# A change to a kernel

A Trainium2 kernel in raw Bass for eight cores. Each change is traced through the code before it is run; then its result is given, and at the end why.

## The inputs

The reference program's inputs, by name, type and shape, before any split over the cores:

~~~text
dense_ctx: float32 [2048, 16]
ids: int32 [2048, 32]
tbl_0: float32 [12500, 256]
tbl_1: float32 [1000, 256]
tbl_2: float32 [1250, 256]
tbl_3: float32 [12500, 256]
tbl_4: float32 [1250, 256]
tbl_5: float32 [1250, 256]
tbl_6: float32 [1000, 256]
tbl_7: float32 [12500, 256]
tbl_8: float32 [12500, 256]
tbl_9: float32 [1250, 256]
tbl_10: float32 [1250, 256]
tbl_11: float32 [1250, 256]
tbl_12: float32 [1250, 256]
tbl_13: float32 [1250, 256]
tbl_14: float32 [1250, 256]
tbl_15: float32 [1250, 256]
tbl_16: float32 [1250, 256]
tbl_17: float32 [12500, 256]
tbl_18: float32 [1000, 256]
tbl_19: float32 [1250, 256]
tbl_20: float32 [12500, 256]
tbl_21: float32 [12500, 256]
tbl_22: float32 [1250, 256]
tbl_23: float32 [1000, 256]
tbl_24: float32 [1000, 256]
tbl_25: float32 [1000, 256]
tbl_26: float32 [1250, 256]
tbl_27: float32 [1250, 256]
tbl_28: float32 [1000, 256]
tbl_29: float32 [1250, 256]
tbl_30: float32 [1250, 256]
tbl_31: float32 [1000, 256]
W_top1: float32 [512, 512]
b_top1: float32 [512]
W_top2: float32 [512, 256]
b_top2: float32 [256]
W_top3: float32 [256, 1]
~~~

## The kernel

This version passes the check below.

~~~python
from contextlib import ExitStack
import concourse.bass as bass
from concourse import mybir
P = 128
F32 = mybir.dt.float32
F32R = mybir.dt.float32r
I32 = mybir.dt.int32
U32 = mybir.dt.uint32
ALU = mybir.AluOpType
ACT = mybir.ActivationFunctionType
CORES = 8
N_FEAT = 32
DEPTH = 256
HALVES = DEPTH // P
N_DENSE = 16
TILES = 2
ROWS = TILES * P
LOOKED = (1, 6, 18, 23, 24, 25)
N_LOOK = len(LOOKED)
GATHERED = tuple(f for f in range(N_FEAT) if f not in LOOKED)
F = len(GATHERED)
SLOTS = GATHERED + LOOKED
ROW_TILES = 8
CHUNKS = 2 * N_LOOK
CHUNK_TILES = ROW_TILES // 2
GATHERS = ROWS * F // P
UNITS = GATHERS // 2
UNIT = 2 * P
LAST_UNIT = UNITS - 1
SPLIT_FROM = 2
SPLIT_CHUNK = 2 * SPLIT_FROM
PART_RING = 3
assert UNITS * UNIT == ROWS * F
X_RING = 28
PACE = 320
ONEHOT_RING = 4
STAGES_KEPT = 4
QUAD = P // N_FEAT
Q = P // QUAD
QUADS = TILES * Q
GROUP = 4
GROUPS = QUADS // GROUP
TILE_GROUPS = Q // GROUP
K_TILES = 4
B = 8
BLOCKS = ((8, 0), (16, 0), (24, 0), (24, 16))
SQUARES = (8, 24)
EARLY_BLOCKS, LATE_BLOCKS = (1, 2), (0, 3)
T_COLUMNS = (slice(16, 24), slice(24, 32), slice(0, 16))
T_PIECES = len(T_COLUMNS)
WARM_FIRST, WARM_IDS, WARM_LAST = 28, 8, 8
TABLE_AT = (0, 1, 3, 5, 7, 9)
LOOK_AT = {TABLE_AT[n]: (2 * n, 2 * n + 1) for n in range(N_LOOK)}
DOTS_FROM = TABLE_AT[-1]
SPLIT_AT = {TABLE_AT[n - 2]: (2 * n, 2 * n + 1) for n in range(SPLIT_FROM, N_LOOK)}
QUADS_A_STEP = 5
def quads_until(step):
    if step < DOTS_FROM:
        return 0
    whole = UNIT * min(step, UNITS) // F // QUAD
    return whole if step >= UNITS else min(whole, QUADS_A_STEP * (step - DOTS_FROM + 1))
def groups_until(step):
    return quads_until(step) // GROUP
FIRST_DONE = next(step for step in range(UNITS) if quads_until(step) >= Q)
STAGES = (None, None, "turn", "layer1a", "layer1b", "layer2", "layer3")
FIRST_TILE_AT = {FIRST_DONE + k: what for k, what in enumerate(STAGES)}
LAYER1_PARTS = {"layer1a": (0, 1), "layer1b": (2, 3)}
def by_dve(u):
    if u <= DOTS_FROM:
        return u % 2 == 0
    if FIRST_DONE < u <= FIRST_DONE + 2:
        return False
    return u % 2 == 0 and u != LAST_UNIT
def copied_by_dve(u):
    return sum(by_dve(v) or v == LAST_UNIT for v in range(u))
def copied_by_act(u):
    return sum(not by_dve(v) for v in range(u))
HALF_QUADS = (UNIT * LAST_UNIT + P) // F // QUAD
def unit_spans(u, at=0, end=UNIT):
    spans = []
    while at < end:
        row, slot = divmod(UNIT * u + at, F)
        left = end - at
        if slot or left < F:
            piece = (at, row, 1, slot, min(F - slot, left))
        else:
            piece = (at, row, left // F, 0, F)
        spans.append(piece)
        at += piece[2] * piece[4]
    return spans
def row_places():
    return [(q // Q, Q * j + q % Q) for q in range(QUADS) for j in range(QUAD)]
def operand_rows():
    def row(a, b):
        i, m = sorted((SLOTS[a], SLOTS[b]))
        return i * (2 * N_FEAT - i - 1) // 2 + (m - i - 1)
    n_pairs = N_FEAT * (N_FEAT - 1) // 2
    rows = []
    for m0, i0 in BLOCKS:
        for m in range(m0, m0 + B):
            for i in range(i0, i0 + 2 * B):
                if m == i:
                    rows.append(n_pairs + B * SQUARES.index(m0) + m - m0)
                elif m0 <= i < m:
                    rows.append(row(i - B, m - B))
                else:
                    rows.append(row(i, m))
    assert sorted(rows) == list(range(n_pairs + N_DENSE))
    return rows
def build(nc, ids, ids_looked, joined, tables, dense, w1, b1, w2, b2, w3, y):
    H1, H2 = w1.shape[2], w2.shape[2]
    M1, M2 = H1 // P, H2 // P
    TABLE_P = tables[0].shape[0]
    TABLE_SPLIT = TABLE_P // 16 * 16
    with ExitStack() as ctx:
        def sb(name, shape, dt=F32):
            return ctx.enter_context(nc.sbuf_tensor(name, shape, dt))
        def ps(name, shape):
            return ctx.enter_context(nc.psum_tensor(name, shape, F32))
        def sem(name):
            return ctx.enter_context(nc.semaphore(name))
        ids_sb = sb("ids_sb", [P, 2, GATHERS], I32)
        rows_sb = sb("rows_sb", [P, GATHERS], U32)
        X = sb("X", [P, X_RING, DEPTH])
        pace = sb("pace", [P, PACE])
        XT = sb("XT", [P, HALVES, ROWS, N_FEAT])
        ids_row = XT[0:1, 0, 0:N_LOOK * ROWS // N_FEAT, :].bitcast(I32).rearrange("p b f -> p (b f)").rearrange("p (n r) -> p n r", n=N_LOOK)
        ids_f32 = sb("ids_f32", [1, N_LOOK, ROWS], F32R)
        ones = sb("ones", [1, P], F32R)
        ones_f32 = sb("ones_f32", [1, P])
        row_of = sb("row_of", [P, ROW_TILES])
        stage = [sb(f"stage{k}", [P, ROW_TILES, DEPTH]) for k in range(STAGES_KEPT)]
        def chunk_of(q):
            n, c = divmod(q, 2)
            return stage[n % STAGES_KEPT][0:TABLE_P, CHUNK_TILES * c:CHUNK_TILES * (c + 1), :]
        onehot = [sb(f"onehot{k}", [P, CHUNK_TILES, ROWS], F32R) for k in range(ONEHOT_RING)]
        part_hi = [sb(f"part_hi{k}", [P, CHUNK_TILES, DEPTH], F32R) for k in range(PART_RING)]
        part_lo = [sb(f"part_lo{k}", [P, CHUNK_TILES, DEPTH], F32R) for k in range(PART_RING)]
        Z = sb("Z", [P, N_FEAT, Q])
        T = sb("T", [P, 2, N_FEAT, N_FEAT // 2])
        TT = sb("TT", [P, K_TILES, P])
        h1 = sb("h1", [P, M1, P])
        h2 = sb("h2", [P, M2, P])
        y_sb = sb("y_sb", [1, TILES, P])
        dense_sb = sb("dense_sb", [P, TILES, N_DENSE])
        w1_sb = sb("w1_sb", [P, K_TILES, H1])
        w2_sb = sb("w2_sb", [P, M1, H2])
        w3_sb = sb("w3_sb", [P, M2])
        b1_sb = sb("b1_sb", [P, M1])
        b2_sb = sb("b2_sb", [P, M2])
        ident = sb("ident", [P, P])
        below = sb("below", [P, B, B])
        xt_ps = [ps(f"xt_ps{k}", [P, HALVES, UNIT]) for k in range(2)]
        dots_ps = [ps(f"dots_ps{k}", [P, GROUP, P]) for k in range(2)]
        def turned_rows(u, h):
            return xt_ps[u % 2][:, h, :]
        def last_rows(e, h):
            if e == 0:
                return xt_ps[LAST_UNIT % 2][:, h, 0:P]
            return (xt_ps[1 - LAST_UNIT % 2][:, 0, 0:P], banks[0][:, 0, :])[h]
        banks = [ps(f"bank{k}", [P, 4, P]) for k in range(4)]
        look_ps = [[banks[h][:, 2 * k:2 * k + 2, :].rearrange("p a b -> p (a b)") for h in range(HALVES)] for k in range(2)]
        PAIR_TILES = CHUNK_TILES // 2
        x_ps = [banks[2 + b][:, :, :].rearrange("p (r a) d -> p r (a d)", r=PAIR_TILES) for b in range(2)]
        turn_banks = [banks[0:3], [xt_ps[0][:, :, :].rearrange("p h (k b) -> p (h k) b", b=P),
                                   dots_ps[0],
                                   xt_ps[1][:, :, :].rearrange("p h (k b) -> p (h k) b", b=P)]]
        TURNED_AT = {EARLY_BLOCKS[0]: (0, 0), EARLY_BLOCKS[1]: (1, 0), LATE_BLOCKS[0]: (2, 0), LATE_BLOCKS[1]: (2, 1)}
        H2_BANK = (0, 1)
        Y_BANK = 2
        WARM_BANK = 3
        ids_ps = [dots_ps[n // 2 % 2][:, 2 * (n % 2):2 * (n % 2) + 2, :].rearrange("p a b -> p (a b)") for n in range(N_LOOK)]
        ID_PAIRS = (N_LOOK + 1) // 2
        ids_landed = sem("ids_landed")
        ids_row_landed = sem("ids_row_landed")
        ids_f32_ready = sem("ids_f32_ready")
        ones_ready = sem("ones_ready")
        ids_spread = sem("ids_spread")
        table_landed = [sem(f"table_landed{n}") for n in range(N_LOOK)]
        dense_landed = sem("dense_landed")
        w1_landed = sem("w1_landed")
        w2_landed = sem("w2_landed")
        small_landed = sem("small_landed")
        gathered = [sem(f"gathered{g}") for g in range(GATHERS)]
        paced = sem("paced")
        rows_ready = sem("rows_ready")
        row_of_ready = sem("row_of_ready")
        onehot_ready = sem("onehot_ready")
        looked_up = sem("looked_up")
        hi_ready = sem("hi_ready")
        x_staged = sem("x_staged")
        lo_ready = sem("lo_ready")
        looked_stored = sem("looked_stored")
        ident_zeroed = sem("ident_zeroed")
        ident_ready = sem("ident_ready")
        below_ready = sem("below_ready")
        turned = sem("turned")
        xt_by_dve = sem("xt_by_dve")
        xt_by_act = sem("xt_by_act")
        dots_done = sem("dots_done")
        z_by_dve = sem("z_by_dve")
        z_by_act = sem("z_by_act")
        z_turned = sem("z_turned")
        squares_set = sem("squares_set")
        t_ready = sem("t_ready")
        c_turned = sem("c_turned")
        tt_by_dve = sem("tt_by_dve")
        tt_by_act = sem("tt_by_act")
        h1_summed = sem("h1_summed")
        h1_by_act = sem("h1_by_act")
        h1_by_dve = sem("h1_by_dve")
        h2_summed = sem("h2_summed")
        h2_by_act = sem("h2_by_act")
        h2_by_dve = sem("h2_by_dve")
        y_summed = sem("y_summed")
        y_ready = sem("y_ready")
        y_stored = sem("y_stored")
        block = ctx.enter_context(nc.Block())
        @block.sync
        def _(sp):
            def load_table(n):
                if n >= STAGES_KEPT:
                    assert n - STAGES_KEPT < SPLIT_FROM
                    sp.wait_ge(looked_up, 2 * HALVES * (n - STAGES_KEPT + 1))
                for rows in (slice(0, TABLE_SPLIT), slice(TABLE_SPLIT, TABLE_P)):
                    sp.dma_start(stage[n % STAGES_KEPT][rows, :, :], tables[n][rows, :, :]).then_inc(table_landed[n], 16)
            sp.dma_start(ids_sb[:, :, :], ids).then_inc(ids_landed, 16)
            sp.dma_start(ids_row[:, :, :], ids_looked).then_inc(ids_row_landed, 16)
            for n in range(N_LOOK):
                load_table(n)
            sp.dma_start(dense_sb[:, :, :], dense).then_inc(dense_landed, 16)
            sp.dma_start(w1_sb[:, :, :], w1).then_inc(w1_landed, 16)
            sp.dma_start(w2_sb[:, :, :], w2).then_inc(w2_landed, 16)
            sp.dma_start(b1_sb[:, :], b1).then_inc(small_landed, 16)
            sp.dma_start(b2_sb[:, :], b2).then_inc(small_landed, 16)
            sp.dma_start(w3_sb[:, :], w3).then_inc(small_landed, 16)
            sp.wait_ge(y_ready, TILES)
            sp.dma_start(y, y_sb[:, :, :].rearrange("o t b -> o (t b)")).then_inc(y_stored, 16)
            sp.wait_ge(y_stored, 16)
        @block.gpsimd
        def _(pool):
            pool.iota(row_of[:, :], pattern=[[1, ROW_TILES]], base=0, channel_multiplier=ROW_TILES,
                      allow_small_or_imprecise_dtypes=True).then_inc(row_of_ready, 1)
            pool.memset(ones_f32[:, :], 1.0).then_inc(ones_ready, 1)
            pool.memset(ident[:, :], 0.0).then_inc(ident_zeroed, 1)
            pool.wait_ge(ident_zeroed, 1)
            pool.affine_select(out=ident[:, :], in_=ident[:, :], compare_op=ALU.not_equal, fill=1.0,
                               base=0, pattern=[[-1, P]], channel_multiplier=1).then_inc(ident_ready, 1)
            pool.memset(below[:, :, :], 1.0).then_inc(below_ready, 1)
            pool.wait_ge(below_ready, 1)
            pool.affine_select(out=below[:, :, :], in_=below[:, :, :], compare_op=ALU.is_gt, fill=0.0, base=0,
                               pattern=[[1, B], [-1, B]], channel_multiplier=0).then_inc(below_ready, 1)
            pool.wait_ge(rows_ready, 1)
            for g in range(GATHERS):
                if g > 0:
                    if g >= X_RING and g % 2 == 0:
                        pool.wait_ge(turned, (g - X_RING) // 2 + 1)
                    pool.memset(pace[:, :], 0.0).then_inc(paced, 1)
                    pool.wait_ge(paced, g)
                pool.indirect_dma_start(
                    X[:, g % X_RING, :], None, joined, bass.IndirectOffsetOnAxis(rows_sb[:, g:g + 1], 0)
                ).then_inc(gathered[g], 16)
        @block.tensor
        def _(pe):
            def wait_copied(u):
                if copied_by_dve(u):
                    pe.wait_ge(xt_by_dve, copied_by_dve(u))
                if copied_by_act(u):
                    pe.wait_ge(xt_by_act, copied_by_act(u))
            def turn_unit(u):
                if u >= 2:
                    wait_copied(u - 1)
                for e in range(2):
                    g = 2 * u + e
                    pe.wait_ge(gathered[g], 16)
                    for h in range(HALVES):
                        last = pe.transpose(turned_rows(u, h)[:, e * P:(e + 1) * P], X[:, g % X_RING, h * P:(h + 1) * P],
                                            ident[:, :])
                last.then_inc(turned, 1)
            def turn_half(e):
                if e == 0:
                    wait_copied(LAST_UNIT - 1)
                else:
                    wait_copied(LAST_UNIT)
                    pe.wait_ge(y_ready, 1)
                g = 2 * LAST_UNIT + e
                pe.wait_ge(gathered[g], 16)
                for h in range(HALVES):
                    last = pe.transpose(last_rows(e, h), X[:, g % X_RING, h * P:(h + 1) * P], ident[:, :])
                last.then_inc(turned, 1)
            def keep_warm(turns):
                for _ in range(turns):
                    pe.transpose(banks[WARM_BANK][:, 0, :], ident[:, :], ident[:, :])
            def spread_ids(pair):
                if pair >= 2:
                    pe.wait_ge(onehot_ready, 4 * (pair - 1))
                tables_left = min(2, N_LOOK - 2 * pair)
                pe.matmul(dots_ps[pair % 2][:, 0:2 * tables_left, :].rearrange("p a b -> p (a b)"), ones[:, :],
                          ids_f32[:, 2 * pair:2 * pair + tables_left, :].rearrange("p n b -> p (n b)"),
                          start=True, stop=True).then_inc(ids_spread, 1)
            def look_up(q):
                n, c = divmod(q, 2)
                if c == 0:
                    pe.wait_ge(table_landed[n], 32)
                pe.wait_ge(onehot_ready, q + 1)
                if n < SPLIT_FROM:
                    for h in range(HALVES):
                        if c == 0 and n > 0:
                            pe.wait_ge(looked_stored, HALVES * (n - 1) + h + 1)
                        for r in range(CHUNK_TILES):
                            last = pe.matmul(look_ps[n % 2][h], chunk_of(q)[:, r, h * P:(h + 1) * P],
                                             onehot[q % ONEHOT_RING][0:TABLE_P, r, :].bitcast(F32),
                                             start=(c == 0 and r == 0), stop=(c == 1 and r == CHUNK_TILES - 1))
                        last.then_inc(looked_up, 1)
                    return
                at = q - SPLIT_CHUNK
                for part, ready, count in ((part_hi, hi_ready, at + 1), (part_lo, lo_ready, 2 * at + 2)):
                    pe.wait_ge(ready, count)
                    for h in range(HALVES):
                        if c == 0 and part is part_hi:
                            pe.wait_ge(looked_stored, HALVES * (n - 1) + h + 1)
                        for r in range(CHUNK_TILES):
                            last = pe.matmul(look_ps[n % 2][h], part[q % PART_RING][0:TABLE_P, r, h * P:(h + 1) * P],
                                             onehot[q % ONEHOT_RING][0:TABLE_P, r, :],
                                             start=(c == 0 and part is part_hi and r == 0),
                                             stop=(c == 1 and part is part_lo and r == CHUNK_TILES - 1))
                        if part is part_lo:
                            last.then_inc(looked_up, 1)
            def dots(first, end):
                for q in range(first, end):
                    g, place = divmod(q, GROUP)
                    if q == 0:
                        pe.wait_ge(looked_stored, HALVES * N_LOOK)
                    if g >= 2 and place == 0:
                        pe.wait_ge(z_by_dve, g - 1)
                        pe.wait_ge(z_by_act, g - 1)
                    for h in range(HALVES):
                        rows = XT[:, h, QUAD * q:QUAD * (q + 1), :].rearrange("p b f -> p (b f)")
                        last = pe.matmul(dots_ps[g % 2][:, place, :], rows, rows,
                                         start=(h == 0), stop=(h == HALVES - 1))
                    if place == GROUP - 1:
                        last.then_inc(dots_done, 1)
            def turn_c(t, blocks):
                if t > 0:
                    pe.wait_ge(y_ready, t)
                for k in blocks:
                    bank, place = TURNED_AT[k]
                    m0, i0 = BLOCKS[k]
                    if k in EARLY_BLOCKS:
                        pe.wait_ge(z_turned, T_PIECES * t + EARLY_BLOCKS.index(k) + 1)
                    else:
                        pe.wait_ge(t_ready, t + 1)
                    pe.transpose(turn_banks[t][bank][:, place, :], T[:, i0 // (2 * B), m0:m0 + B, :].rearrange("p m i -> p (m i)"),
                                 ident[:, :]).then_inc(c_turned, 1)
            def layer1(t, m, blocks):
                for k in blocks:
                    if k in EARLY_BLOCKS:
                        pe.wait_ge(tt_by_act, len(EARLY_BLOCKS) * t + EARLY_BLOCKS.index(k) + 1)
                    else:
                        pe.wait_ge(tt_by_dve, t + 1)
                    last = pe.matmul(banks[m][:, m, :], w1_sb[:, k, m * P:(m + 1) * P], TT[:, k, :],
                                     start=(k == EARLY_BLOCKS[0]), stop=(k == LATE_BLOCKS[-1]))
                if LATE_BLOCKS[-1] in blocks:
                    last.then_inc(h1_summed, 1)
            def layer2(t):
                for k in range(M1):
                    if k == 0:
                        pe.wait_ge(h1_by_dve, M1 // 2 * t + 1)
                    pe.wait_ge((h1_by_act, h1_by_dve)[k % 2], M1 // 2 * t + k // 2 + 1)
                    for m in range(M2):
                        last = pe.matmul(banks[H2_BANK[m]][:, m, :], w2_sb[:, k, m * P:(m + 1) * P], h1[:, k, :],
                                         start=(k == 0), stop=(k == M1 - 1))
                        if k == M1 - 1:
                            last.then_inc(h2_summed, 1)
            def layer3(t):
                for k in range(M2):
                    pe.wait_ge((h2_by_act, h2_by_dve)[k], t + 1)
                    last = pe.matmul(banks[Y_BANK][0:1, 3, :], w3_sb[:, k:k + 1], h2[:, k, :],
                                     start=(k == 0), stop=(k == M2 - 1))
                last.then_inc(y_summed, 1)
            pe.wait_ge(ident_ready, 1)
            keep_warm(WARM_FIRST)
            pe.wait_ge(ids_f32_ready, 2)
            for pair in range(2):
                spread_ids(pair)
            keep_warm(WARM_IDS)
            for step in range(UNITS):
                for q in LOOK_AT.get(step, ()):
                    look_up(q)
                    if q % 4 == 3 and q // 4 + 2 < ID_PAIRS:
                        spread_ids(q // 4 + 2)
                if step != LAST_UNIT:
                    turn_unit(step)
                else:
                    turn_half(0)
                if quads_until(step) > quads_until(step - 1):
                    wait_copied(step)
                    dots(quads_until(step - 1), quads_until(step))
                what = FIRST_TILE_AT.get(step)
                if what == "turn":
                    turn_c(0, EARLY_BLOCKS + LATE_BLOCKS)
                if what == "layer1a":
                    pe.wait_ge(w1_landed, 16)
                    pe.wait_ge(w2_landed, 16)
                    pe.wait_ge(small_landed, 48)
                for m in LAYER1_PARTS.get(what, ()):
                    layer1(0, m, EARLY_BLOCKS + LATE_BLOCKS)
                if what == "layer2":
                    layer2(0)
                if what == "layer3":
                    layer3(0)
            pe.wait_ge(xt_by_dve, copied_by_dve(LAST_UNIT) + 1)
            dots(quads_until(UNITS - 1), HALF_QUADS)
            turn_half(1)
            pe.wait_ge(xt_by_dve, copied_by_dve(LAST_UNIT) + 2)
            pe.wait_ge(xt_by_act, copied_by_act(UNITS))
            dots(HALF_QUADS, QUADS)
            keep_warm(WARM_LAST)
            turn_c(TILES - 1, EARLY_BLOCKS)
            for k in EARLY_BLOCKS:
                for m in range(M1):
                    layer1(TILES - 1, m, (k,))
                    if k == EARLY_BLOCKS[1] and m == 0:
                        turn_c(TILES - 1, LATE_BLOCKS)
            for m in range(M1):
                layer1(TILES - 1, m, LATE_BLOCKS)
            layer2(TILES - 1)
            layer3(TILES - 1)
        def copy_turned(engine_copy, u):
            for at, row, rows, slot, slots in unit_spans(u):
                done = engine_copy(XT[:, :, row:row + rows, slot:slot + slots],
                                   xt_ps[u % 2][:, :, at:at + rows * slots].rearrange("p h (b f) -> p h b f", f=slots))
            return done
        def copy_last_turned(engine_copy, e, h):
            for at, row, rows, slot, slots in unit_spans(LAST_UNIT, e * P, (e + 1) * P):
                done = engine_copy(XT[:, h, row:row + rows, slot:slot + slots],
                                   last_rows(e, h)[:, at - e * P:at - e * P + rows * slots].rearrange("p (b f) -> p b f", f=slots))
            return done
        def copy_dots(engine_copy, g, samples):
            first = GROUP * g % Q
            for j in samples:
                own = slice(N_FEAT * j, N_FEAT * (j + 1))
                done = engine_copy(Z[own, :, first:first + GROUP].rearrange("p m q -> p q m"), dots_ps[g % 2][own, :, own])
            return done
        @block.vector
        def _(dve):
            def make_onehot(q):
                n, c = divmod(q, 2)
                if c == 0:
                    dve.wait_ge(ids_spread, n // 2 + 1)
                if q >= ONEHOT_RING:
                    dve.wait_ge(looked_up, HALVES * (q - ONEHOT_RING + 1))
                rows = row_of[0:TABLE_P, CHUNK_TILES * c:CHUNK_TILES * (c + 1)].rearrange("p (r o) -> p r o", o=1)
                each = ids_ps[n][0:TABLE_P, :].rearrange("p (o b) -> p o b", o=1)
                shape = [TABLE_P, CHUNK_TILES, ROWS]
                dve.tensor_tensor(onehot[q % ONEHOT_RING][0:TABLE_P, :, :], each.broadcast_to(shape), rows.broadcast_to(shape),
                                  ALU.is_equal).then_inc(onehot_ready, 1)
            def make_lo(q):
                at = q - SPLIT_CHUNK
                if at >= PART_RING:
                    dve.wait_ge(looked_up, HALVES * (q - PART_RING + 1))
                dve.wait_ge(hi_ready, at + 1)
                for b in range(2):
                    tiles = slice(PAIR_TILES * b, PAIR_TILES * (b + 1))
                    dve.wait_ge(x_staged, 2 * at + b + 1)
                    dve.tensor_tensor(part_lo[q % PART_RING][0:TABLE_P, tiles, :], x_ps[b][0:TABLE_P],
                                      part_hi[q % PART_RING][0:TABLE_P, tiles, :].bitcast(F32),
                                      ALU.subtract).then_inc(lo_ready, 1)
            def group_dots(g):
                dve.wait_ge(dots_done, g + 1)
                copy_dots(dve.tensor_copy, g, range(0, QUAD // 2)).then_inc(z_by_dve, 1)
            def turn_z(t):
                dve.wait_ge(z_by_dve, TILE_GROUPS * (t + 1))
                dve.wait_ge(z_by_act, TILE_GROUPS * (t + 1))
                if t > 0:
                    dve.wait_ge(c_turned, K_TILES * t)
                for columns in T_COLUMNS:
                    dve.transpose(T[:, :, columns, :].rearrange("p c m i -> p m c i"), Z[:, columns, :]).then_inc(z_turned, 1)
                if t == 0:
                    dve.wait_ge(below_ready, 2)
                    dve.wait_ge(dense_landed, 16)
                dve.wait_ge(z_turned, T_PIECES * (t + 1))
                def square(m):
                    return T[:, m // (2 * B), m:m + B, m % (2 * B):m % (2 * B) + B]
                for m in SQUARES:
                    done = dve.copy_predicated(square(m), below[:, :, :].bitcast(U32), square(m - B))
                done.then_inc(squares_set, 1)
                dve.wait_ge(squares_set, t + 1)
                for s, m in enumerate(SQUARES):
                    half = T[:, m // (2 * B), :, :].rearrange("p m i -> p (m i)")
                    at = m * 2 * B + m % (2 * B)
                    diagonal = half[:, at:at + (B - 1) * (2 * B + 1) + 1:2 * B + 1]
                    done = dve.tensor_copy(diagonal, dense_sb[:, t, B * s:B * s + B])
                done.then_inc(t_ready, 1)
            def operand(t):
                dve.wait_ge(c_turned, K_TILES * (t + 1))
                dve.tensor_copy(TT[:, 0:K_TILES:3, :], turn_banks[t][2][:, 0:2, :]).then_inc(tt_by_dve, 1)
            def relu1(t, m):
                dve.wait_ge(h1_summed, M1 * t + m + 1)
                dve.tensor_scalar(h1[:, m, :], banks[m][:, m, :], b1_sb[:, m:m + 1], 0.0,
                                  ALU.add, ALU.max).then_inc(h1_by_dve, 1)
            def relu2(t):
                m = 1
                dve.wait_ge(h2_summed, M2 * t + m + 1)
                dve.tensor_scalar(h2[:, m, :], banks[H2_BANK[m]][:, m, :], b2_sb[:, m:m + 1], 0.0,
                                  ALU.add, ALU.max).then_inc(h2_by_dve, 1)
            dve.wait_ge(ids_landed, 16)
            dve.tensor_tensor(rows_sb[:, :], ids_sb[:, 0, :], ids_sb[:, 1, :], ALU.add).then_inc(rows_ready, 1)
            dve.wait_ge(row_of_ready, 1)
            for q in range(ONEHOT_RING):
                make_onehot(q)
            for step in range(UNITS):
                if by_dve(step):
                    dve.wait_ge(turned, step + 1)
                    copy_turned(dve.tensor_copy, step).then_inc(xt_by_dve, 1)
                if step == LAST_UNIT:
                    dve.wait_ge(turned, UNITS)
                    for h in range(HALVES):
                        done = copy_last_turned(dve.tensor_copy, 0, h)
                    done.then_inc(xt_by_dve, 1)
                for q in LOOK_AT.get(step, ()):
                    if q + ONEHOT_RING < CHUNKS:
                        make_onehot(q + ONEHOT_RING)
                for q in SPLIT_AT.get(step, ()):
                    make_lo(q)
                for g in range(groups_until(step - 1), groups_until(step)):
                    group_dots(g)
                    if g == TILE_GROUPS - 1:
                        turn_z(0)
                what = FIRST_TILE_AT.get(step)
                if what == "turn":
                    operand(0)
                if what == "layer1a":
                    dve.wait_ge(small_landed, 48)
                for m in LAYER1_PARTS.get(what, ()):
                    if m % 2 == 1:
                        relu1(0, m)
                if what == "layer2":
                    relu2(0)
            dve.wait_ge(turned, UNITS + 1)
            copy_last_turned(dve.tensor_copy, 1, 0).then_inc(xt_by_dve, 1)
            for g in range(groups_until(UNITS - 1), GROUPS):
                group_dots(g)
            turn_z(TILES - 1)
            operand(TILES - 1)
            for m in range(1, M1, 2):
                relu1(TILES - 1, m)
            relu2(TILES - 1)
        @block.scalar
        def _(act):
            def copy(dst, src):
                return act.activation(dst, src, ACT.Copy)
            def make_hi(q):
                at = q - SPLIT_CHUNK
                act.wait_ge(table_landed[q // 2], 32)
                if at >= PART_RING:
                    act.wait_ge(looked_up, HALVES * (q - PART_RING + 1))
                copy(part_hi[q % PART_RING][0:TABLE_P], chunk_of(q)).then_inc(hi_ready, 1)
                for b in range(2):
                    if at > 0:
                        act.wait_ge(lo_ready, 2 * (at - 1) + b + 1)
                    copy(x_ps[b][0:TABLE_P], chunk_of(q)[:, PAIR_TILES * b:PAIR_TILES * (b + 1), :]).then_inc(x_staged, 1)
            def store_looked(n):
                for h in range(HALVES):
                    act.wait_ge(looked_up, HALVES * (2 * n + 1) + h + 1)
                    copy(XT[:, h, :, F + n], look_ps[n % 2][h]).then_inc(looked_stored, 1)
            def group_dots(g):
                act.wait_ge(dots_done, g + 1)
                if g == TILE_GROUPS:
                    act.wait_ge(z_turned, T_PIECES)
                copy_dots(copy, g, range(QUAD // 2, QUAD)).then_inc(z_by_act, 1)
            def operand(t):
                for e, k in enumerate(EARLY_BLOCKS):
                    act.wait_ge(c_turned, K_TILES * t + e + 1)
                    copy(TT[:, k, :], turn_banks[t][e][:, 0, :]).then_inc(tt_by_act, 1)
            def relu1(t, m):
                act.wait_ge(h1_summed, M1 * t + m + 1)
                act.activation(h1[:, m, :], banks[m][:, m, :], ACT.Relu,
                               bias=b1_sb[:, m:m + 1]).then_inc(h1_by_act, 1)
            def relu2(t):
                m = 0
                act.wait_ge(h2_summed, M2 * t + m + 1)
                act.activation(h2[:, m, :], banks[H2_BANK[m]][:, m, :], ACT.Relu,
                               bias=b2_sb[:, m:m + 1]).then_inc(h2_by_act, 1)
            def out(t):
                act.wait_ge(y_summed, t + 1)
                copy(y_sb[:, t, :], banks[Y_BANK][0:1, 3, :]).then_inc(y_ready, 1)
            act.wait_ge(ones_ready, 1)
            copy(ones[:, :], ones_f32[:, :]).then_inc(ids_f32_ready, 1)
            act.wait_ge(ids_row_landed, 16)
            copy(ids_f32[:, :, :], ids_row[:, :, :]).then_inc(ids_f32_ready, 1)
            for step in range(UNITS):
                for q in LOOK_AT.get(step, ()):
                    if q % 2 == 1:
                        store_looked(q // 2)
                if step != LAST_UNIT and not by_dve(step):
                    act.wait_ge(turned, step + 1)
                    copy_turned(copy, step).then_inc(xt_by_act, 1)
                for q in SPLIT_AT.get(step, ()):
                    make_hi(q)
                for g in range(groups_until(step - 1), groups_until(step)):
                    group_dots(g)
                what = FIRST_TILE_AT.get(step)
                if what == "turn":
                    operand(0)
                if what == "layer1a":
                    act.wait_ge(small_landed, 48)
                for m in LAYER1_PARTS.get(what, ()):
                    if m % 2 == 0:
                        relu1(0, m)
                if what == "layer2":
                    relu2(0)
                if what == "layer3":
                    out(0)
            act.wait_ge(turned, UNITS + 1)
            copy_last_turned(copy, 1, 1).then_inc(xt_by_act, 1)
            for g in range(groups_until(UNITS - 1), GROUPS):
                group_dots(g)
            operand(TILES - 1)
            for m in range(0, M1, 2):
                relu1(TILES - 1, m)
            relu2(TILES - 1)
            out(TILES - 1)
def kernel(**inputs):
    import numpy as np
    import concourse.bacc as bacc
    from concourse.bass_utils import run_bass_kernel_spmd
    nc = bacc.Bacc("TRN2", target_bir_lowering=False, num_devices=1)
    per_core = [{} for _ in range(CORES)]
    def given(name, parts):
        parts = [np.ascontiguousarray(a) for a in parts]
        for arrays, a in zip(per_core, parts):
            arrays[name] = a
        return nc.dram_tensor(name, parts[0].shape, mybir.dt.from_np(parts[0].dtype), kind="ExternalInput").ap()
    def same(name, a):
        return given(name, [np.ascontiguousarray(a)] * CORES)
    joined = [np.asarray(inputs[f"tbl_{f}"]) for f in GATHERED]
    before = np.cumsum([0] + [t.shape[0] for t in joined[:-1]]).astype(np.int32)
    def pairs(a):
        return a.reshape(GATHERS, P).T
    ids_in = np.asarray(inputs["ids"])
    assert ids_in.shape[0] == CORES * ROWS
    ids = ids_in[:, list(GATHERED)].reshape(CORES, ROWS, F)
    before = pairs(np.broadcast_to(before, (ROWS, F)))
    ids = given("ids", [np.stack([pairs(ids[c]), before], axis=1) for c in range(CORES)])
    ids_looked = given("ids_looked", list(ids_in[:, list(LOOKED)].reshape(CORES, ROWS, N_LOOK).transpose(0, 2, 1)[:, None]))
    joined = same("joined", np.concatenate(joined, axis=0))
    tables = [np.asarray(inputs[f"tbl_{f}"]) for f in LOOKED]
    tables = [same(f"tbl_{f}", t.reshape(-1, ROW_TILES, DEPTH)) for f, t in zip(LOOKED, tables)]
    tile, lane = np.array(row_places()).T
    dense_in = np.asarray(inputs["dense_ctx"]).reshape(CORES, ROWS, N_DENSE)
    dense = np.empty((CORES, P, TILES, N_DENSE), dense_in.dtype)
    dense[:, lane, tile] = dense_in
    dense = given("dense_ctx", list(dense))
    def by_partition(w):
        return w.reshape(-1, P, w.shape[1]).transpose(1, 0, 2)
    w1 = same("w1", by_partition(np.asarray(inputs["W_top1"])[operand_rows()]))
    b1 = same("b1", np.asarray(inputs["b_top1"]).reshape(-1, P).T)
    w2 = same("w2", by_partition(np.asarray(inputs["W_top2"])))
    b2 = same("b2", np.asarray(inputs["b_top2"]).reshape(-1, P).T)
    w3 = same("w3", np.asarray(inputs["W_top3"]).reshape(-1, P).T)
    y = nc.dram_tensor("y", (1, ROWS), F32, kind="ExternalOutput").ap()
    build(nc, ids, ids_looked, joined, tables, dense, w1, b1, w2, b2, w3, y)
    result = run_bass_kernel_spmd(nc, per_core, core_ids=list(range(CORES)))
    y = np.stack([r["y"][0] for r in result.results])
    return y[:, tile * P + lane].reshape(-1, 1)
~~~

## The check

Each version is built for the chip and then run in the instruction-level simulator with its race detector on. The run must end, and the outputs must be finite and agree with the reference within bounds. A version can fail by a data race, a semaphore race, a deadlock, NaN or inf, wrong values, a read of memory that it has not written, or a refusal by the build. The simulator fills memory that was never written with NaN and refuses most reads of bytes that still belong to an earlier tile. The race detector takes semaphore waits and drains, with what follows from them, as order. Queue order serves between TensorE's matmuls and transposes, except in the row-tile case below; on another engine it does not order a compute instruction's write after an earlier compute instruction's read, whatever the distance. It also counts as data races, when nothing orders them, two engines on one PSUM bank and 32-partition quadrant, reads included; two matmuls from different row tiles of one tiling mode into one bank and quadrant; and two Pool instructions in which different Q7 cores both read or both write the same 16 partitions, the cores being counted from each operand's start partition. A wait on an engine's compute instruction covers its earlier compute instructions. Most reads of SBUF or PSUM bytes last written under another tensor's name are refused, padding included.

## Change 1, to the kernel above

~~~diff
--- before.py
+++ after.py
@@ -27,14 +27,14 @@
 UNITS = GATHERS // 2
 UNIT = 2 * P
 LAST_UNIT = UNITS - 1
-SPLIT_FROM = 2
+SPLIT_FROM = 1
 SPLIT_CHUNK = 2 * SPLIT_FROM
 PART_RING = 3
 assert UNITS * UNIT == ROWS * F
 X_RING = 28
 PACE = 320
 ONEHOT_RING = 4
-STAGES_KEPT = 4
+STAGE_RING = 8
 QUAD = P // N_FEAT
 Q = P // QUAD
 QUADS = TILES * Q
@@ -49,11 +49,15 @@
 T_COLUMNS = (slice(16, 24), slice(24, 32), slice(0, 16))
 T_PIECES = len(T_COLUMNS)
 WARM_FIRST, WARM_IDS, WARM_LAST = 28, 8, 8
-TABLE_AT = (0, 1, 3, 5, 7, 9)
-LOOK_AT = {TABLE_AT[n]: (2 * n, 2 * n + 1) for n in range(N_LOOK)}
-DOTS_FROM = TABLE_AT[-1]
-SPLIT_AT = {TABLE_AT[n - 2]: (2 * n, 2 * n + 1) for n in range(SPLIT_FROM, N_LOOK)}
+FIRST_CHUNKS = 3
+LOOK_AT = {0: tuple(range(FIRST_CHUNKS)), **{step: (FIRST_CHUNKS + step - 1,) for step in range(1, CHUNKS - FIRST_CHUNKS + 1)}}
+DOTS_FROM = CHUNKS - FIRST_CHUNKS
+ONEHOTS_AHEAD = 2
 QUADS_A_STEP = 5
+def copied_at(step):
+    if step < DOTS_FROM:
+        return (step - 1,) if step > 0 else ()
+    return (step - 1, step) if step == DOTS_FROM else (step,)
 def quads_until(step):
     if step < DOTS_FROM:
         return 0
@@ -129,10 +133,9 @@
         ones = sb("ones", [1, P], F32R)
         ones_f32 = sb("ones_f32", [1, P])
         row_of = sb("row_of", [P, ROW_TILES])
-        stage = [sb(f"stage{k}", [P, ROW_TILES, DEPTH]) for k in range(STAGES_KEPT)]
+        stage = [sb(f"stage{k}", [P, CHUNK_TILES, DEPTH]) for k in range(STAGE_RING)]
         def chunk_of(q):
-            n, c = divmod(q, 2)
-            return stage[n % STAGES_KEPT][0:TABLE_P, CHUNK_TILES * c:CHUNK_TILES * (c + 1), :]
+            return stage[q % STAGE_RING][0:TABLE_P, :, :]
         onehot = [sb(f"onehot{k}", [P, CHUNK_TILES, ROWS], F32R) for k in range(ONEHOT_RING)]
         part_hi = [sb(f"part_hi{k}", [P, CHUNK_TILES, DEPTH], F32R) for k in range(PART_RING)]
         part_lo = [sb(f"part_lo{k}", [P, CHUNK_TILES, DEPTH], F32R) for k in range(PART_RING)]
@@ -168,7 +171,7 @@
         TURNED_AT = {EARLY_BLOCKS[0]: (0, 0), EARLY_BLOCKS[1]: (1, 0), LATE_BLOCKS[0]: (2, 0), LATE_BLOCKS[1]: (2, 1)}
         H2_BANK = (0, 1)
         Y_BANK = 2
-        WARM_BANK = 3
+        WARM_BANK, WARM_BANK_EARLY = 3, 1
         ids_ps = [dots_ps[n // 2 % 2][:, 2 * (n % 2):2 * (n % 2) + 2, :].rearrange("p a b -> p (a b)") for n in range(N_LOOK)]
         ID_PAIRS = (N_LOOK + 1) // 2
         ids_landed = sem("ids_landed")
@@ -176,7 +179,7 @@
         ids_f32_ready = sem("ids_f32_ready")
         ones_ready = sem("ones_ready")
         ids_spread = sem("ids_spread")
-        table_landed = [sem(f"table_landed{n}") for n in range(N_LOOK)]
+        chunk_landed = [sem(f"chunk_landed{q}") for q in range(CHUNKS)]
         dense_landed = sem("dense_landed")
         w1_landed = sem("w1_landed")
         w2_landed = sem("w2_landed")
@@ -218,16 +221,21 @@
         block = ctx.enter_context(nc.Block())
         @block.sync
         def _(sp):
-            def load_table(n):
-                if n >= STAGES_KEPT:
-                    assert n - STAGES_KEPT < SPLIT_FROM
-                    sp.wait_ge(looked_up, 2 * HALVES * (n - STAGES_KEPT + 1))
+            def load_chunk(q):
+                n, c = divmod(q, 2)
+                if q >= STAGE_RING:
+                    freed = q - STAGE_RING
+                    if freed < SPLIT_CHUNK:
+                        sp.wait_ge(looked_up, HALVES * (freed + 1))
+                    else:
+                        sp.wait_ge(x_staged, 2 * (freed - SPLIT_CHUNK + 1))
                 for rows in (slice(0, TABLE_SPLIT), slice(TABLE_SPLIT, TABLE_P)):
-                    sp.dma_start(stage[n % STAGES_KEPT][rows, :, :], tables[n][rows, :, :]).then_inc(table_landed[n], 16)
+                    sp.dma_start(stage[q % STAGE_RING][rows, :, :],
+                                 tables[n][rows, CHUNK_TILES * c:CHUNK_TILES * (c + 1), :]).then_inc(chunk_landed[q], 16)
             sp.dma_start(ids_sb[:, :, :], ids).then_inc(ids_landed, 16)
             sp.dma_start(ids_row[:, :, :], ids_looked).then_inc(ids_row_landed, 16)
-            for n in range(N_LOOK):
-                load_table(n)
+            for q in range(CHUNKS):
+                load_chunk(q)
             sp.dma_start(dense_sb[:, :, :], dense).then_inc(dense_landed, 16)
             sp.dma_start(w1_sb[:, :, :], w1).then_inc(w1_landed, 16)
             sp.dma_start(w2_sb[:, :, :], w2).then_inc(w2_landed, 16)
@@ -288,9 +296,9 @@
                 for h in range(HALVES):
                     last = pe.transpose(last_rows(e, h), X[:, g % X_RING, h * P:(h + 1) * P], ident[:, :])
                 last.then_inc(turned, 1)
-            def keep_warm(turns):
+            def keep_warm(turns, bank):
                 for _ in range(turns):
-                    pe.transpose(banks[WARM_BANK][:, 0, :], ident[:, :], ident[:, :])
+                    pe.transpose(banks[bank][:, 0, :], ident[:, :], ident[:, :])
             def spread_ids(pair):
                 if pair >= 2:
                     pe.wait_ge(onehot_ready, 4 * (pair - 1))
@@ -300,8 +308,7 @@
                           start=True, stop=True).then_inc(ids_spread, 1)
             def look_up(q):
                 n, c = divmod(q, 2)
-                if c == 0:
-                    pe.wait_ge(table_landed[n], 32)
+                pe.wait_ge(chunk_landed[q], 32)
                 pe.wait_ge(onehot_ready, q + 1)
                 if n < SPLIT_FROM:
                     for h in range(HALVES):
@@ -379,11 +386,11 @@
                                      start=(k == 0), stop=(k == M2 - 1))
                 last.then_inc(y_summed, 1)
             pe.wait_ge(ident_ready, 1)
-            keep_warm(WARM_FIRST)
+            keep_warm(WARM_FIRST, WARM_BANK_EARLY)
             pe.wait_ge(ids_f32_ready, 2)
             for pair in range(2):
                 spread_ids(pair)
-            keep_warm(WARM_IDS)
+            keep_warm(WARM_IDS, WARM_BANK_EARLY)
             for step in range(UNITS):
                 for q in LOOK_AT.get(step, ()):
                     look_up(q)
@@ -415,7 +422,7 @@
             pe.wait_ge(xt_by_dve, copied_by_dve(LAST_UNIT) + 2)
             pe.wait_ge(xt_by_act, copied_by_act(UNITS))
             dots(HALF_QUADS, QUADS)
-            keep_warm(WARM_LAST)
+            keep_warm(WARM_LAST, WARM_BANK)
             turn_c(TILES - 1, EARLY_BLOCKS)
             for k in EARLY_BLOCKS:
                 for m in range(M1):
@@ -510,19 +517,20 @@
             for q in range(ONEHOT_RING):
                 make_onehot(q)
             for step in range(UNITS):
-                if by_dve(step):
-                    dve.wait_ge(turned, step + 1)
-                    copy_turned(dve.tensor_copy, step).then_inc(xt_by_dve, 1)
+                for q in LOOK_AT.get(step, ()):
+                    if ONEHOT_RING <= q + ONEHOTS_AHEAD < CHUNKS:
+                        make_onehot(q + ONEHOTS_AHEAD)
+                    if q >= SPLIT_CHUNK:
+                        make_lo(q)
+                for u in copied_at(step):
+                    if by_dve(u):
+                        dve.wait_ge(turned, u + 1)
+                        copy_turned(dve.tensor_copy, u).then_inc(xt_by_dve, 1)
                 if step == LAST_UNIT:
                     dve.wait_ge(turned, UNITS)
                     for h in range(HALVES):
                         done = copy_last_turned(dve.tensor_copy, 0, h)
                     done.then_inc(xt_by_dve, 1)
-                for q in LOOK_AT.get(step, ()):
-                    if q + ONEHOT_RING < CHUNKS:
-                        make_onehot(q + ONEHOT_RING)
-                for q in SPLIT_AT.get(step, ()):
-                    make_lo(q)
                 for g in range(groups_until(step - 1), groups_until(step)):
                     group_dots(g)
                     if g == TILE_GROUPS - 1:
@@ -552,7 +560,7 @@
                 return act.activation(dst, src, ACT.Copy)
             def make_hi(q):
                 at = q - SPLIT_CHUNK
-                act.wait_ge(table_landed[q // 2], 32)
+                act.wait_ge(chunk_landed[q], 32)
                 if at >= PART_RING:
                     act.wait_ge(looked_up, HALVES * (q - PART_RING + 1))
                 copy(part_hi[q % PART_RING][0:TABLE_P], chunk_of(q)).then_inc(hi_ready, 1)
@@ -591,13 +599,16 @@
             copy(ids_f32[:, :, :], ids_row[:, :, :]).then_inc(ids_f32_ready, 1)
             for step in range(UNITS):
                 for q in LOOK_AT.get(step, ()):
-                    if q % 2 == 1:
-                        store_looked(q // 2)
-                if step != LAST_UNIT and not by_dve(step):
-                    act.wait_ge(turned, step + 1)
-                    copy_turned(copy, step).then_inc(xt_by_act, 1)
-                for q in SPLIT_AT.get(step, ()):
-                    make_hi(q)
+                    if q >= SPLIT_CHUNK:
+                        make_hi(q)
+                    if q > 0 and q % 2 == 0:
+                        store_looked(q // 2 - 1)
+                for u in copied_at(step):
+                    if u == DOTS_FROM:
+                        store_looked(N_LOOK - 1)
+                    if u != LAST_UNIT and not by_dve(u):
+                        act.wait_ge(turned, u + 1)
+                        copy_turned(copy, u).then_inc(xt_by_act, 1)
                 for g in range(groups_until(step - 1), groups_until(step)):
                     group_dots(g)
                 what = FIRST_TILE_AT.get(step)
~~~

### Trace

1. Hunks in order.
 - Constants: `SPLIT_FROM = 1`, so `SPLIT_CHUNK = 2`; `STAGE_RING = 8`.
 - Schedule: `LOOK_AT` becomes {0: (0,1,2), 1: (3,), ..., 9: (11,)}; `DOTS_FROM = 9`; `copied_at` is new; `SPLIT_AT` goes.
 - `stage`: eight half-table buffers.
 - Warm-up turns before the steps go to bank 1.
 - Semaphores `chunk_landed[q]`, 32 each, replace `table_landed[n]`.
 - SP: `load_chunk`.
 - PE: `look_up` waits per chunk.
 - DVE: one-hots two ahead, `make_lo` before the copies, copies a step late.
 - ACT: `make_hi`, then `store_looked`, then copies a step late.

2. Constants. F = 26, GATHERS = 256*26/128 = 52, UNITS = 26, LAST_UNIT = 25. `DOTS_FROM` was 9 and is 9 again, so `quads_until`, `by_dve` and FIRST_DONE keep their values. Space: stage was 4*8*256*4 = 32 KiB per partition and is 8*4*256*4 = 32 KiB, with no growth. Semaphores gain six, to about 120 of 256.

3. Loads. Chunk q waits from q = 8: freed 0 needs looked_up 2; q = 9, freed 1, needs 4; q = 10, freed 2, needs x_staged 2; q = 11, freed 3, needs 4. Chunks 0 and 1 are read only by fp32 matmuls, each incrementing looked_up per half. Chunk 2 is read by ACT only: the hi copy and two x copies, the last raising x_staged to 2. An ACT completion wait covers the hi copy before it. Does anything else read chunk 2? `look_up` uses part_hi and part_lo for n >= 1. The reuse is ordered. Each load is two DMAs of 16, and the waits are 32 on a semaphore of its own. The source slice `tables[n][rows, 4c:4c+4, :]` keeps 1024 contiguous elements, the same shape as the destination.

4. looked_up counts: each chunk gives 2, since a split chunk increments in the part_lo loop for each half. `store_looked(n)` waits 2*(2n+1)+h+1, the odd chunk's half h. These increments all come from PE in queue order, so a value has one meaning.

5. PE step 0: look_up(0), look_up(1), look_up(2), turn_unit(0). look_up(0) and (1) need onehots 0 and 1, made in the DVE preamble, which makes four. The preamble's n = 1 wait is ids_spread 1. look_up(2): hi_ready 1, then for c == 0 `looked_stored >= HALVES*0+h+1` = 1, 2. ACT step 0 runs q = 0 (no action), q = 1 (no action), q = 2: make_hi(2), then store_looked(0). make_hi(2) waits only on chunk_landed[2]; store_looked(0) waits looked_up 3 and 4, from chunk 1, ahead on PE. No cycle. The table-1 matmuls write look_ps[1], columns 256 onward of banks 0 and 1. That is the same bank as look_ps[0], so the wait on table 0's stores orders PE against ACT reads there, half by half.

6. Do the part_lo matmuls of h = 0 or the following ones collide with ACT? store_looked(0) h = 1 reads bank 1 and PE enters bank 1 after looked_stored 2. For store_looked(1) ACT reads after looked_up 7 and 8; PE's chunk 4 waits for looked_stored 3 and 4 before each bank. Between, h = 0's increment 7 comes in chunk 3's part_lo, when PE is on bank 1. Good. `start=True` clears a bank's bits, but the prior group is stopped and stored.

7. DVE step 0. q = 0: `4 <= 2` false; q = 1: false; q = 2: make_onehot(4), waiting ids_spread 2 and `looked_up >= HALVES*(4-4+1)` = 2, satisfied by chunk 0; then make_lo(2): hi_ready 1, x_staged 1 and 2. Step 1: q = 3 gives make_onehot(5), looked_up 4, then make_lo(3). In general q gives onehot q+2 needing chunk q-2 finished, which PE does before chunk q. The last is q = 9, onehot 11; q = 10 and 11 are excluded. Onehots 4 to 11 are each made once, by q = 2 to 9.

8. spread_ids(2) runs after look_up(3), waiting onehot_ready 4*(2-1) = 4, pair 0's. It overwrites dots_ps[0], whose readers are onehots 0 to 3. Onehot 8 waits ids_spread 3, at q = 6 in step 4; PE spreads in step 1. Is DVE reading dots_ps[0] then? Onehots 4 to 7 read dots_ps[1]. Fine. The dots at step 9 overwrite both banks: onehots 8 to 11 read dots_ps[0], and look_up(11) waits onehot_ready 12 before.

9. part rings. make_hi(q) at at >= 3 waits looked_up 2*(q-2): chunk q-3 finished. q = 5: 6, chunk 2. make_lo is the same for part_lo. x_ps: ACT writes b after lo_ready 2(at-1)+b+1, so after DVE's reads. x_ps uses banks 2 and 3.

10. Is there an early collision on the warm-up bank? Now split starts during step 0, when ACT may write banks 2 and 3 at once after chunk 2 lands, while warm turns may run on PE. The warm turns use bank 1, so banks 2 and 3 are PE-free. Who else uses bank 1? look_up(0) h = 1, PE itself, in queue order. The first ACT read there waits looked_up 4, after the warm turns on the same queue. The transposes have full-array tiles. `keep_warm(WARM_LAST, WARM_BANK)` is unchanged on bank 3.

11. Are banks 2 and 3 clear at the other end? The last x_ps read is make_lo(11), DVE step 9. PE's turn_c and layer1 come after FIRST_DONE, later than look_up(11)'s wait on lo_ready 2*9+2 = 20. Ordered, and banks[0]'s stores precede dots via looked_stored 12.

12. Copies. `copied_at`: steps 0 none; 1 → 0; ... 8 → 7; 9 → 8, 9; 10 → 10 onward. Every unit is copied once, in order. Step 25 gives 25, guarded by by_dve(25) false and the ACT exclusion. Does PE deadlock? turn_unit(u) waits for copies through u-2. PE step 2: look_up(4), turn_unit(2) waits unit 0 copied by DVE. DVE step 1: onehot 5, lo(3), copy of 0 waits turned 1. lo(3) needs hi(3), ACT step 1, after store_looked(0), all met. PE step 3: look_up(5), turn_unit(3) needs unit 1, copied by ACT in step 2 after make_hi(4), store_looked(1).

13. store_looked(1) in ACT step 2 needs chunk 3 done, PE step 1, which needs lo(3), DVE step 1, and onehot 3. DVE step 1 then copies unit 0, turned 1 from PE step 0. PE look_up(4) needs hi(4), lo(4), store 1; DVE step 2 does onehot 6 (looked_up 6, chunk 2), then lo(4). ACT's make_hi(4) has at = 2, and x waits lo_ready 3, 4 from lo(3). No cycle. Middle, PE step 6: look_up(8) needs hi(8), lo(8), store 3 (chunk 7, step 5); ACT step 5 earlier copies unit 4 only if its parity is ACT's, with turned 5 from PE step 4.

14. Step 9, the last look-up. PE: look_up(11), turn_unit(9) waits unit 7 (ACT, step 8), then wait_copied(9) covers units through 8, dots need looked_stored 12. DVE: lo(11), copy of 8 (even, DVE), 9 odd is ACT. ACT: make_hi(11), unit 8 skipped, u = 9: store_looked(5) needs chunk 11 done, then unit 9 copy needs turned 10. PE reaches turned 10 without that store. Closed. DVE's group_dots follows at g by `groups_until(9)`: 5 quads, one group; dots_done 1 is issued after the store.

15. ids_row aliases the head of XT: `ids_row` lies on partition 0, rows 0 to 47 (1536 words) of h = 0. Its reader is ACT's ids_f32 copy. DVE's copy of unit 0 waits turned 1, which follows PE's wait ids_f32_ready 2. ACT's stores write XT slots 26 to 31 over that region after ACT's own read: looked_up follows PE's wait on ids_f32_ready, hence ordered. Both columns and slots are disjoint between writers.

16. The SP loads wait: chunk 10 needs x_staged 2, chunk 11 needs 4, and the dense and weight loads follow. Chunk 8 needs looked_up 2. x_staged 4 needs lo_ready from lo(2): no dependence on chunks 8 or more. X ring: gathers wait turned values, unaffected. The gathers X[0..] need rows_ready, first on DVE.

17. Values: table 1 now goes through the F32R hi plus lo split, which tables 2 to 5 already use; the sum restores nearly fp32 precision. hi[0:TABLE_P] is written whole, and the table-1 group is `start` at chunk 2 part_hi, `stop` at chunk 3 part_lo. WAR: onehot 4 overwrites slot 0, read by PE chunk 0, waited. Part slot 2→5 is waited. DVE's own onehot_ready counts stay in order.

18. Forecast: the trace gives an order for each reuse. The riskiest new access is ACT staging table 1 into banks 2 and 3 during the early PE turns; moving those turns to `WARM_BANK_EARLY` = 1 closes it, with looked_up 3 and 4 guarding ACT's first read in banks 0 and 1. A pass is expected.

Verdict before the run: it passes the check (chance of passing: 88 in 100).

### Result

The version passed the check. It also gave the right result on a Trainium2 chip.

## Why change 1 passed

A near version failed with a data race:

~~~text
PsumBankConflict: PSUM bank conflict (core 0): Activation WRITE(bank3) and the earlier PE WRITE(bank3) both use PSUM bank 7, partitions 0-31, and nothing orders them: the earlier instruction is PE instruction #38 and engine Activation is only synchronized with PE instructions through #0.
Prior Instruction I-415 :  PE Matmult out=[dt.float32@bank3_set:[[512, 128], [1, 128]]] in=[dt.float32@ident_set:[[128, 128], [1, 128]], dt.float32@ident_set:[[128, 128], [1, 128]]] start_tensor_calc=True stop_tensor_calc=True is_transpose=True tile_size=(128, 128) tile_position=(0, 0) 
[cut]
~~~

From that version to this one:

~~~diff
--- before.py
+++ after.py
@@ -172,5 +172,5 @@
         H2_BANK = (0, 1)
         Y_BANK = 2
-        WARM_BANK = 3
+        WARM_BANK, WARM_BANK_EARLY = 3, 1
         ids_ps = [dots_ps[n // 2 % 2][:, 2 * (n % 2):2 * (n % 2) + 2, :].rearrange("p a b -> p (a b)") for n in range(N_LOOK)]
         ID_PAIRS = (N_LOOK + 1) // 2
@@ -297,7 +297,7 @@
                     last = pe.transpose(last_rows(e, h), X[:, g % X_RING, h * P:(h + 1) * P], ident[:, :])
                 last.then_inc(turned, 1)
-            def keep_warm(turns):
+            def keep_warm(turns, bank):
                 for _ in range(turns):
-                    pe.transpose(banks[WARM_BANK][:, 0, :], ident[:, :], ident[:, :])
+                    pe.transpose(banks[bank][:, 0, :], ident[:, :], ident[:, :])
             def spread_ids(pair):
                 if pair >= 2:
@@ -387,9 +387,9 @@
                 last.then_inc(y_summed, 1)
             pe.wait_ge(ident_ready, 1)
-            keep_warm(WARM_FIRST)
+            keep_warm(WARM_FIRST, WARM_BANK_EARLY)
             pe.wait_ge(ids_f32_ready, 2)
             for pair in range(2):
                 spread_ids(pair)
-            keep_warm(WARM_IDS)
+            keep_warm(WARM_IDS, WARM_BANK_EARLY)
             for step in range(UNITS):
                 for q in LOOK_AT.get(step, ()):
@@ -423,5 +423,5 @@
             pe.wait_ge(xt_by_act, copied_by_act(UNITS))
             dots(HALF_QUADS, QUADS)
-            keep_warm(WARM_LAST)
+            keep_warm(WARM_LAST, WARM_BANK)
             turn_c(TILES - 1, EARLY_BLOCKS)
             for k in EARLY_BLOCKS:
~~~

The weakest place is the start of the run. With `SPLIT_FROM = 1`, ACT runs `make_hi(2)` in step 0 before `store_looked(0)`. That path waits only on `chunk_landed[2]`, since `at` is 0, so no wait orders ACT after any PE work. Its copies into `x_ps` write banks 2 and 3 while PE may still be in the warm-up turns.

In the kernel before the change, `store_looked(0)` stood ahead of the first `make_hi` on ACT, and its wait on `looked_up` 3 and 4 covered the earlier turns into bank 3.

The near version kept those turns on `WARM_BANK = 3`. Its message names the pair: an Activation write to bank3 and a PE transpose of `ident` into bank3, with ACT synchronized with PE only through #0. Here `keep_warm(WARM_FIRST, WARM_BANK_EARLY)` and the `WARM_IDS` call write `banks[1]`. ACT first touches that bank in `store_looked(0)` at h = 1, after `looked_up` 4.

The rule, in the message and in the Trainium skill's PSUM page, is that two engines may not use one bank and quadrant unordered.

The closing turns stay on bank 3, after `look_up(11)` has waited for `lo_ready` 20.

The trace in hindsight. Step 10 decided it: it saw that ACT may write banks 2 and 3 while the warm turns run, and found them moved to bank 1.

Step 2 is false where it says "about 120 of 256": `build` declares 106 semaphores, namely 52 `gathered`, 12 `chunk_landed` and 42 others. The conclusion that they fit stands.

The other counts checked hold, among them `looked_up` 7 and 8 in step 6, `lo_ready` 20 in step 11 and onehots 4 to 11 in step 7. The pass settles for the simulator the doubts over deadlock in steps 12 to 14 and over ring reuse in steps 3 and 9. The chip run shows right values.

To carry over. When a change lets an engine write PSUM banks earlier in the run, check what else writes those banks at that time, scratch turns included, and which wait orders the two engines, since an earlier store's wait may have been the only order.
